# A change to a kernel

A Trainium2 kernel in raw Bass. Each change is traced through the code before it is run; then its result is given, and at the end why.

## The inputs

From the reference program:

~~~python
kernel_name = 'mk_conv_seq_d2_conv_nhwc192_r4_908793'
~~~

The reference program's inputs, by name, type and shape:

~~~text
x: float32 [32, 56, 56, 48]
L0_conv_W1: float32 [16, 48]
L0_conv_b1: float32 [16]
L0_conv_W2: float32 [16, 16]
L0_conv_b2: float32 [16]
L0_conv_mask_token: float32 [8, 16]
L0_conv_Wh: float32 [2304, 16]
L0_conv_bh: float32 [2304]
L0_conv_Wd: float32 [16, 48]
L0_conv_bd: float32 [16]
L0_conv_Wu: float32 [48, 16]
L0_conv_bu: float32 [48]
L1_conv_ln1_g: float32 [48]
L1_conv_ln1_b: float32 [48]
L1_conv_w_qkv: float32 [48, 144]
L1_conv_b_qkv: float32 [144]
L1_conv_bias_table: float32 [169, 6]
L1_conv_w_proj: float32 [48, 48]
L1_conv_b_proj: float32 [48]
L1_conv_ln2_g: float32 [48]
L1_conv_ln2_b: float32 [48]
L1_conv_w_ffn1: float32 [3, 3, 48, 192]
L1_conv_bn1_scale: float32 [192]
L1_conv_bn1_shift: float32 [192]
L1_conv_w_ffn2: float32 [1, 1, 192, 48]
L1_conv_bn2_scale: float32 [48]
L1_conv_bn2_shift: float32 [48]
~~~

## The kernel

This version passes the check below. Parts that the changes do not touch are left out, as marked.

~~~python
from contextlib import ExitStack
import numpy as np
import concourse.bass as bass
from concourse import mybir
F32 = mybir.dt.float32
F32R = mybir.dt.float32r
ALU = mybir.AluOpType
ACT = mybir.ActivationFunctionType
AX = mybir.AxisListType
B, H, W, C = 32, 56, 56, 48
D, M = 16, 8
WS, SHIFT, HEADS = 7, 3, 6
HD = C // HEADS
HID = 4 * C
HA, HB = 128, HID - 128
N = WS * WS
NWC = W // WS
HW = H * W
# ... lines 19 to 22 left out
PAIRS = GI // 2
# ... lines 24 to 27 left out
C1 = H // R1
FIRST = 2
STORES = 5
BO = 64
PP = BO + C
T2 = WS * W
RC = H // WS
CHUNKS = RC * B // 2
QP = BO + N
WD = 2 * BO
VW = 2 * HD + 2
HN = HEADS * N
DUOS = NWC // 2
YW = W + 2
TY = WS * YW
XP = W + SHIFT
# ... lines 44 to 75 left out
def layer0(nc, x, pack, x1s):
    ctx = ExitStack()
    with ctx:
        def sb(name, shape, dtype=F32):
            return ctx.enter_context(nc.sbuf_tensor(name, shape, dtype))
        def sem(name):
            return ctx.enter_context(nc.semaphore(name))
# ... lines 83 to 87 left out
        mid = sb("mid", [128, 2, T1])
        down_hi = sb("down_hi", [128, H + 2, W + 2], F32R)
        down_lo = sb("down_lo", [128, H + 2, W + 2], F32R)
# ... lines 91 to 105 left out
        ps = [ctx.enter_context(nc.psum_tensor(f"pa{i}", [128, 512], F32)) for i in range(8)]
        weights_in = sem("l0_weights_in")
# ... lines 108 to 125 left out
        def cols(c):
            return slice(c * T1, (c + 1) * T1)
        block = ctx.enter_context(nc.Block())
        @block.sync
        def _(sp):
            sp.dma_start(cw[:, :], pack).then_inc(weights_in, 16)
            def load(k, g):
                for part, signal in ((slice(0, FIRST * T1), x_in[k]), (slice(FIRST * T1, HW), x_rest_in[k])):
                    for p in range(PAIRS):
                        sp.dma_start(xt[k][:, p, part], x[bass.ds((g * PAIRS + p) * P1, P1), part]).then_inc(signal, 16)
            def store(k, g):
                wrap = SHIFT * W
                for start, end, chunks in ((0, 3, 3), (3, 5, 5), (5, RC - 1, C1)):
                    sp.wait_ge(x1_done, (g * C1 + chunks) * PAIRS + 1)
                    for p in range(PAIRS):
                        pair = g * PAIRS + p
                        sp.dma_start(x1s[start:end, pair, :, :].rearrange("n c t -> c n t"),
                                     xt[k][:, p, wrap + start * T2:wrap + end * T2].rearrange(
                                         "c (n t) -> c n t", n=end - start)).then_inc(x_out[k], 16)
                        if start == 0:
                            sp.dma_start(x1s[RC - 1, pair, :, T2 - wrap:T2], xt[k][:, p, 0:wrap]).then_inc(x_out[k], 16)
                        if end == RC - 1:
                            sp.dma_start(x1s[RC - 1, pair, :, 0:T2 - wrap], xt[k][:, p, wrap + end * T2:HW]).then_inc(x_out[k], 16)
# ... lines 149 to 159 left out
        def _(pool):
# ... lines 161 to 163 left out
            with pool.Fori(0, GROUPS) as g:
                for c in range(C1):
                    inner = (slice(None), slice(1 + c * R1, 1 + (c + 1) * R1), slice(1, 1 + W))
                    pool.wait_ge(down_hi_set, g * C1 + c + 1)
                    pool.tensor_tensor(down_lo[inner], mid[:, c % 2, :].rearrange("q (r n) -> q r n", r=R1), down_hi[inner],
                                       ALU.subtract).then_inc(down_split, 1)
                for c in range(C1):
                    pool.wait_ge(conv_hi_set, g * C1 + c + 1)
                    pool.tensor_tensor(conv_lo[:, c % 2, :], mid[:, c % 2, :], conv_hi[:, c % 2, :],
                                       ALU.subtract).then_inc(conv_split, 1)
        @block.tensor
        def _(pe):
            pe.wait_ge(weights_in, 16)
            pe.wait_ge(wu_set, 1)
            with pe.Fori(0, GROUPS // 2) as gg:
                for k in range(2):
# ... lines 180 to 221 left out
                    for c in range(C1 + 1):
# ... lines 223 to 233 left out
                        if c >= 1:
                            pe.wait_ge(conv_split, g * C1 + c)
                            for p in range(PAIRS):
                                if c >= 2:
                                    pe.wait_ge(x1_done, (g * C1 + c - 2) * PAIRS + p + 2)
                                rows = slice(p * P1, (p + 1) * P1)
# ... lines 240 to 244 left out
        def _(act):
            act.wait_ge(weights_in, 16)
            act.wait_ge(pad_zero, 1)
            with act.Fori(0, GROUPS // 2) as gg:
                for k in range(2):
                    g = gg * 2 + k
                    for c in range(C1 + 1):
                        if c < C1:
                            if c >= 2:
                                act.wait_ge(down_split, g * C1 + c - 1)
                            for q in range(2):
                                act.wait_ge(in_mm, (g * C1 + c) * 2 + q + 1)
                                for i in range(2):
                                    rows = slice(64 * q + 32 * i, 64 * q + 32 * i + 32)
                                    ins = act.activation(mid[rows, c % 2, :], ps[2 * (c % 2) + q][64 * i + 32:64 * i + 64, 0:T1],
                                                         ACT.Gelu_apprx_sigmoid, bias=w("bd")[rows, :])
                                ins.then_inc(down_done, 1)
                            act.wait_ge(down_done, (g * C1 + c) * 2 + 2)
                            act.activation(down_hi[:, 1 + c * R1:1 + (c + 1) * R1, 1:1 + W],
                                           mid[:, c % 2, :].rearrange("q (r n) -> q r n", r=R1), ACT.Copy).then_inc(down_hi_set, 1)
# ... lines 265 to 271 left out
                    for c in range(C1):
# ... lines 273 to 275 left out
                        act.activation(mid[:, c % 2, :], ps[c % 2][:, 0:T1], ACT.Gelu_apprx_sigmoid).then_inc(gelu_done, 1)
                        act.wait_ge(gelu_done, g * C1 + c + 1)
                        act.activation(conv_hi[:, c % 2, :], mid[:, c % 2, :], ACT.Copy).then_inc(conv_hi_set, 1)
        @block.vector
        def _(dve):
            dve.engine_nop().then_inc(x1_done, 1)
            dve.wait_ge(weights_in, 16)
# ... lines 283 to 285 left out
            with dve.Fori(0, GROUPS // 2) as gg:
                for k in range(2):
                    g = gg * 2 + k
                    for c in range(C1 + 2):
                        if c < C1:
                            if c >= 2:
                                dve.wait_ge(w2_done, g * C1 + c - 1)
                            for q in range(2):
                                dve.wait_ge(down_done, (g * C1 + c) * 2 + q + 1)
                                for i in range(2):
                                    rows = slice(64 * q + 32 * i, 64 * q + 32 * i + 32)
                                    ins = dve.tensor_scalar(hidden[rows, c % 2, :], ps[2 * (c % 2) + q][64 * i:64 * i + 32, 0:T1],
                                                            w("b1")[rows, :], 0.0, op0=ALU.add, op1=ALU.max)
                                ins.then_inc(relu_done, 1)
# ... lines 300 to 334 left out
                    for i in range(GI):
                        ins = dve.tensor_scalar(cwt_hi[:, :, i, :], cw_hi[:, :, :], image[:, i:i + 1], None, op0=ALU.mult)
                    ins.then_inc(cwt_hi_set, 1)
                    dve.wait_ge(cw_lo_set, g + 1)
                    for i in range(GI):
                        ins = dve.tensor_scalar(cwt_lo[:, :, i, :], cw_lo[:, :, :], image[:, i:i + 1], None, op0=ALU.mult)
                    ins.then_inc(cwt_set, 1)
# ... lines 342 to 347 left out
def attention(nc, x1s, pack, x2s, ys):
    ctx = ExitStack()
    with ctx:
        def sb(name, shape, dtype=F32):
            return ctx.enter_context(nc.sbuf_tensor(name, shape, dtype))
        def sem(name):
            return ctx.enter_context(nc.semaphore(name))
# ... lines 355 to 358 left out
        xin = [sb(f"xin{a}", [PP, WS, XP]) for a in range(2)]
        xres = [sb(f"xres{a}", [PP, WS, W]) for a in range(2)]
# ... lines 361 to 370 left out
        on = [sb(f"on{a}", [QP, NWC, C]) for a in range(2)]
        ot = sb("ot", [PP, WS, W])
        xo = [sb(f"xo{a}", [PP, WS, W]) for a in range(2)]
        xc2, sq2, lnv2, rstd2 = sb("xc2", [PP, T2]), sb("sq2", [PP, T2]), sb("lnv2", [PP, T2]), sb("rstd2", [PP, T2])
        y = [sb(f"y{a}", [PP, WS, YW]) for a in range(2)]
# ... lines 376 to 380 left out
        weights_in, xin_zeroed, zeroed, vones_set = sem("at_weights_in"), sem("xin_zeroed"), sem("at_zeroed"), sem("vones_set")
# ... lines 382 to 407 left out
        def each_chunk(body):
            split = (RC - 1) * pairs // 2
# ... lines 410 to 413 left out
            for low, start, end in ((0, EDGE, split), (1, split, last - EDGE)):
                with body.engine.Fori(start, end) as m:
                    body(m * 2, m, 0, low)
                    body(m * 2 + 1, m, 1, low)
# ... lines 418 to 424 left out
        def windows(ap):
            return ap.rearrange("c (r w k) -> c w r k", r=WS, w=NWC)
# ... lines 427 to 432 left out
        def _(sp):
            sp.dma_start(cw[:, :], pack).then_inc(weights_in, 16)
            def load(n, a):
                for i in range(2):
                    sp.dma_start(xin[a][BO * i:BO * i + C, :, 0:W],
                                 x1s[n, C * i:C * i + C, :].rearrange("c (r n) -> c r n", r=WS)).then_inc(x_in[a], 16)
            def load_residual(n, a):
                for i in range(2):
                    sp.dma_start(xres[a][BO * (1 - i):BO * (1 - i) + C, :, :],
                                 x1s[n, C * i:C * i + C, :].rearrange("c (r n) -> c r n", r=WS)).then_inc(xres_in[a], 16)
            def store_x2(n, a):
                sp.wait_ge(x2_set, n + 1)
                for i in range(2):
                    sp.dma_start(x2s[n, C * i:C * i + C, :].rearrange("c (r n) -> c r n", r=WS),
                                 xo[a][BO * (1 - i):BO * (1 - i) + C, :, :]).then_inc(x2_out[a], 16)
            def store_y(n, a):
                sp.wait_ge(y_set, n + 1)
                for i in range(2):
                    sp.dma_start(ys[n, C * i:C * i + C, :].rearrange("c (r n) -> c r n", r=WS),
                                 y[a][BO * i:BO * i + C, :, :]).then_inc(y_out[a], 16)
            def body(n, m, a, low):
# ... lines 454 to 479 left out
        def _(pool):
            for a in range(2):
                ins = pool.memset(xin[a][:, :, :], 0.0)
            ins.then_inc(xin_zeroed, 1)
# ... lines 484 to 486 left out
            ins = pool.memset(sq2[:, :], 0.0)
            ins.then_inc(zeroed, 1)
            pool.wait_ge(weights_in, 16)
            for a in range(2):
                ins = pool.tensor_copy(vs[a][:, :, 2 * HD:VW],
                                       w("couple").unsqueeze(1).to_broadcast([2 * N, 2 * NWC * (HEADS // 2), 2]))
            ins.then_inc(vones_set, 1)
            def shift(n, d):
# ... lines 495 to 498 left out
            def keys(a, wins):
                for win in wins:
                    ins = pool.tensor_tensor(kex[a][:, win, :, :],
                                             ks[:, win, :].unsqueeze(1).to_broadcast([PP, HEADS, N]),
                                             w("head").unsqueeze(2).to_broadcast([PP, HEADS, N]), ALU.mult)
                    if win % 2 == 1:
                        ins.then_inc(kex_set, 1)
# ... lines 506 to 515 left out
            def normalize2(n, m, a):
# ... lines 517 to 519 left out
                pool.tensor_tensor(y[a][:, :, 1:1 + W], xc2[:, :].rearrange("c (r n) -> c r n", r=WS),
                                   rstd2[:, :].rearrange("c (r n) -> c r n", r=WS), ALU.mult).then_inc(ymul_done, 1)
            def body(n, m, a, low):
# ... lines 523 to 526 left out
                shift(n, 1)
                if has(n, 1):
                    keys(1 - a, range(2, NWC))
                shift(n, 3)
# ... lines 531 to 541 left out
        def _(pe):
            pe.wait_ge(weights_in, 16)
# ... lines 544 to 551 left out
            def straight(bank, weights, moving, i):
                rows = slice(BO * i, BO * i + C)
                wide = slice(0, BO) if i == 0 else slice(BO, PP)
                return pe.matmul(bank[wide, 0:T2], weights[rows, wide], moving[rows], start=True, stop=True)
            def crossed(bank, weights, moving, i):
                rows = slice(BO * i, BO * i + C)
# ... lines 558 to 560 left out
            def scores(n, d, a):
# ... lines 562 to 567 left out
                for u in range(2):
                    for img in range(2):
                        win, group = 2 * d + u, slice(BO * img, BO * img + C)
# ... lines 571 to 573 left out
            def transposes(n, d):
# ... lines 575 to 578 left out
                for i in range(2):
                    for j in range(HEADS // 2):
                        part = slice(j * 2 * N, (j + 1) * 2 * N)
# ... lines 582 to 606 left out
            def queries_and_projection(n, first, second):
                if first:
# ... lines 609 to 614 left out
                for i in range(2):
                    if first:
# ... lines 617 to 619 left out
                if first:
# ... lines 621 to 630 left out
            def value_rows(n):
# ... lines 632 to 638 left out
                for win in range(NWC):
                    for img in range(2):
                        rows = slice(BO * img, BO * img + C)
# ... lines 642 to 645 left out
            def centers(n, first, second, a):
                if first:
# ... lines 648 to 652 left out
                for i in range(2):
                    if first:
                        mc = straight(ps_m[:, 0, :], w("center"), xin[a][:, :, SHIFT:XP], i)
                    if second:
                        m2 = crossed(ps_m[:, 1, :], w("center"), xo[a], i)
                if first:
# ... lines 659 to 661 left out
            def variances(n, first, second):
                if first:
# ... lines 664 to 669 left out
                for i in range(2):
                    if first:
# ... lines 672 to 674 left out
                if first:
# ... lines 676 to 678 left out
            def body(n, m, a, low):
# ... lines 680 to 705 left out
            for i in range(2):
                mm = straight(ps_m[:, 0, :], w("center"), xin[0][:, :, SHIFT:XP], i)
# ... lines 708 to 716 left out
            for i in range(2):
                mm = straight(ps_m[:, 0, :], w("center"), xin[1][:, :, SHIFT:XP], i)
# ... lines 719 to 738 left out
        def _(act):
            act.preload_act_table_set("natural_log_exp_and_others")
            def wrap(n, m, a):
                act.wait_ge(x_in[a], m * 32 + 32)
                act.activation(xin[a][:, :, W:XP], xin[a][:, :, 0:SHIFT], ACT.Copy).then_inc(wrapped, 1)
# ... lines 744 to 767 left out
            def outputs(n):
# ... lines 769 to 771 left out
                act.activation(ot[:, :, :].rearrange("c r (w k) -> c w r k", w=NWC),
                               ps_k[0:PP, 0:T2].rearrange("c (w r k) -> c w r k", w=NWC, r=WS), ACT.Copy).then_inc(ot_set, 1)
# ... lines 774 to 808 left out
            def body(n, m, a, low):
# ... lines 810 to 840 left out
            act.wait_ge(weights_in, 16)
# ... lines 842 to 870 left out
        def _(dve):
# ... lines 872 to 876 left out
            dve.wait_ge(weights_in, 16)
# ... lines 878 to 895 left out
            def add_tables(n, d, low):
# ... lines 897 to 899 left out
                dve.tensor_tensor(s_sb[d][:, :, :], ps_s[0:QP, :, 0:HN],
                                  bias[:, low, int(d == DUOS - 1), :].unsqueeze(1).to_broadcast([QP, 2, HN]),
# ... lines 902 to 907 left out
            def shift(n, d):
# ... lines 909 to 912 left out
            def normalize(n):
# ... lines 914 to 916 left out
                dve.tensor_tensor(h[:, :, 0, :].rearrange("c w (r k) -> c w r k", r=WS), windows(xc[:, :]), windows(rstd[:, :]),
# ... lines 918 to 924 left out
                    dve.wait_ge(ot_mm, n - 1)
                dve.tensor_tensor(on[a][:, 4 * half:4 * half + 4, :].rearrange("q w (j i d) -> q (w j) i d", j=HEADS // 2, i=2),
                                  part[:, :, 0:2 * HD].rearrange("q g (i d) -> q g i d", i=2),
                                  rden[half][:, :].rearrange("q (g i) -> q g i", i=2).unsqueeze(3).to_broadcast(
                                      [QP, 4 * (HEADS // 2), 2, HD]), ALU.mult).then_inc(o_set, 1)
            def residual(n, m, a):
                dve.wait_ge(proj_mm, n + 1)
                dve.wait_ge(xres_in[a], m * 32 + 32)
                if has(n, -2):
                    dve.wait_ge(x2_out[a], m * 32)
                rolled = ps_m[0:PP, 1, 0:T2].rearrange("c (r n) -> c r n", r=WS)
                cut = W - SHIFT
                dve.scalar_tensor_tensor(out=xo[a][:, :, SHIFT:W], in0=rolled[:, :, 0:cut], scalar=bps[:, 0:1],
                                         in1=xres[a][:, :, SHIFT:W], op0=ALU.add, op1=ALU.add)
                dve.scalar_tensor_tensor(out=xo[a][:, :, 0:SHIFT], in0=rolled[:, :, cut:W], scalar=bps[:, 0:1],
                                         in1=xres[a][:, :, 0:SHIFT], op0=ALU.add, op1=ALU.add).then_inc(x2_set, 1)
            def value_rows(n, a):
                dve.wait_ge(v_mm, n + 1)
                if has(n, -2):
                    dve.wait_ge(pv_mm, n * 2 - 2)
                blocks = NWC * (HEADS // 2)
                dve.tensor_tensor(vs[a][:, :, 0:2 * HD].rearrange("q (i g) c -> q i g c", i=2),
                                  ps_m[0:2 * N, :, 0:NWC * C].rearrange("q i (g c) -> q i g c", g=blocks),
                                  w("own").unsqueeze(1).unsqueeze(1).to_broadcast([2 * N, 2, blocks, 2 * HD]),
                                  ALU.mult).then_inc(v_set, 1)
            def body(n, m, a, low):
                before2, before, after, _ = has(n, -2), has(n, -1), has(n, 1), has(n, 2)
                if after:
                    normalize(n + 1)
                add_tables(n, 0, low)
                row_max(n, 0)
                shift(n, 0)
                if before2:
                    residual(n - 2, m - 1, a)
                if before:
                    outputs(n - 1, 0, 1 - a)
                add_tables(n, 1, low)
                row_max(n, 1)
                if before:
                    outputs(n - 1, 1, 1 - a)
                add_tables(n, 2, low)
                row_max(n, 2)
                if after:
                    value_rows(n + 1, 1 - a)
                shift(n, 2)
                add_tables(n, 3, low)
                row_max(n, 3)
            normalize(0)
            dve.wait_ge(vones_set, 1)
            value_rows(0, 0)
            body.engine = dve
            each_chunk(body)
            n = CHUNKS
            outputs(n - 1, 0, 1)
            residual(n - 2, CHUNKS // 2 - 1, 0)
            outputs(n - 1, 1, 1)
            residual(n - 1, CHUNKS // 2 - 1, 1)
def feed_forward(nc, x2s, ys, pack, out):
    ctx = ExitStack()
    with ctx:
        def sb(name, shape, dtype=F32):
            return ctx.enter_context(nc.sbuf_tensor(name, shape, dtype))
        def sem(name):
            return ctx.enter_context(nc.semaphore(name))
        rest = 128 - 2 * C
        LOOP = 4
        quad = LOOP * C1
        cw = sb("cw3", [128, PACK3.width])
        wa_hi, wa_lo = sb("wa_hi", [128, 3, HA], F32R), sb("wa_lo", [128, 3, HA], F32R)
        wb_hi, wb_lo = sb("wb_hi", [PP, HA], F32R), sb("wb_lo", [PP, HA], F32R)
        wf_a, wf_b = sb("wf_a", [HA, PP], F32R), sb("wf_b", [2 * HB, PP], F32R)
        ya = [sb(f"ya{a}", [128, H * YW]) for a in range(2)]
        yb = [sb(f"yb{a}", [BO, H * YW]) for a in range(2)]
        ya_hi, ya_lo = sb("ya_hi", [128, H * YW], F32R), sb("ya_lo", [128, H * YW], F32R)
        yb_sp = sb("yb_sp", [PP, H * YW], F32R)
        xr = [sb(f"xr{a}", [C, HW]) for a in range(2)]
        hid_a = sb("hid_a", [HA, 2, T1])
        hid_a_hi, hid_a_lo = sb("hid_a_hi", [HA, 4, T1], F32R), sb("hid_a_lo", [HA, 4, T1], F32R)
        hid_b = sb("hid_b", [2 * HB, 2, T1])
        hid_b_sp = sb("hid_b_sp", [2 * HB, 4, T1], F32R)
# ... lines 1005 to 1011 stand in the diff
        out_done = [sem(f"out_done{a}") for a in range(2)]
        ya_hi_set, yb_hi_set, y_a_set, y_b_set = sem("ya_hi_set"), sem("yb_hi_set"), sem("y_a_set"), sem("y_b_set")
        a_mm, b_mm = sem("a_mm"), sem("b_mm")
        gelu_a_done, gelu_b_done, a_hi_set, b_hi_set = sem("gelu_a_done"), sem("gelu_b_done"), sem("a_hi_set"), sem("b_hi_set")
        a_lo_set, b_lo_set = sem("a_lo_set"), sem("b_lo_set")
        f_mm, f_half_added, shift_added, result = sem("f_mm"), sem("f_half_added"), sem("shift_added"), sem("result")
        Y_DMAS, X_DMAS = 9, 3
        LAST = B * C1 - 1
        def w(name):
            return PACK3.at(cw, name)
        def started(t, n):
            return not isinstance(t, int) or t >= n
        def strip(c):
            return slice(c * R1 * YW, (c + 1) * R1 * YW)
        def each_quad(engine, slots):
            slots(0, False)
# ... lines 1028 to 1059 stand in the diff
                sp.dma_start(xr[a][:, edge:edge + mid].rearrange("c (n t) -> c n t", n=RC - 1),
# ... lines 1061 to 1078 stand in the diff
                load_x(pair + 1, a)
            with sp.Fori(0, B // LOOP - 1) as m:
                for k in range(LOOP):
                    ahead(m, k)
            for k in range(LOOP - 2):
                ahead(B // LOOP - 1, k)
            for a in range(2):
                sp.wait_ge(result, (B - 2 + a) * C1 + C1)
                sp.dma_start(out[B - 2 + a, :, :], xr[a][:, :]).then_inc(out_done[a], 16)
            for a in range(2):
                sp.wait_ge(out_done[a], B // 2 * 16)
        @block.gpsimd
        def _(pool):
# ... lines 1092 to 1098 stand in the diff
                if started(t, C1):
                    pool.wait_ge(a_mm, t - C1 + 1)
                pool.tensor_tensor(ya_lo[:, strip(c)], ya[a][:, strip(c)], ya_hi[:, strip(c)], ALU.subtract).then_inc(y_a_set, 1)
            def hidden_lo(t, T):
                pool.wait_ge(a_hi_set, t + 1)
                if started(t, 4):
                    pool.wait_ge(f_mm, t - 3)
                pool.tensor_tensor(hid_a_lo[:, T % 4, :], hid_a[:, T % 2, :], hid_a_hi[:, T % 4, :], ALU.subtract).then_inc(a_lo_set, 1)
            def slots(m, last):
                for T in range(quad):
                    t = m * quad + T
                    if not last or T + 2 < quad:
                        split_lo(t + 2, (T + 2) % quad)
                    if started(t, 1):
                        hidden_lo(t - 1, (T - 1) % quad)
            for t in range(2):
                split_lo(t, t)
            each_quad(pool, slots)
            hidden_lo(LAST, quad - 1)
        @block.tensor
        def _(pe):
            def pixels(tile, c, kw):
                return tile.rearrange("q (r n) -> q r n", r=H)[:, c * R1:(c + 1) * R1, kw:kw + W]
            def convolve_b(m, t, T):
                for i in range(2):
                    a = (T + i) // C1 % 2
                    if i == 0 or (T + i) % C1 == 0:
                        loads = (m * LOOP + (T + i) // C1) // 2 + 1 if isinstance(m, int) else m * (LOOP // 2) + (T + i) // C1 // 2 + 1
                        pe.wait_ge(ya_in[a], loads * (Y_DMAS * 16))
                        pe.wait_ge(yb_in[a], loads * (Y_DMAS * 16))
                pair = T // 2
                if started(t, 4):
                    pe.wait_ge(gelu_b_done, m * (quad // 2) + pair - 1)
                by_column = w("wa").rearrange("q (k m) -> q k m", k=3)
                for tap in range(4):
                    for i in range(2):
                        a, c = (T + i) // C1 % 2, (T + i) % C1
                        bank = ps_b[pair % 2][HB * i:HB * i + HB, 0:T1]
                        if tap < 3:
                            mm = pe.matmul(bank, by_column[:, tap, HA:HID], pixels(ya[a][:, :], c, tap), start=tap == 0, stop=False)
                        else:
                            mm = pe.matmul(bank, w("wb")[0:C, HA:HID], pixels(yb[a][0:C, :], c, 0), start=False, stop=True)
                mm.then_inc(b_mm, 1)
            def convolve_a(t, T):
                c = T % C1
                pe.wait_ge(y_a_set, t + 1)
                pe.wait_ge(y_b_set, t + 1)
                if started(t, 4):
                    pe.wait_ge(gelu_a_done, t - 3)
                bank = ps_a[T % 4]
                for kw in range(3):
                    for i, (weights, image) in enumerate(((wa_hi, ya_hi), (wa_hi, ya_lo), (wa_lo, ya_hi))):
                        pe.matmul(bank[:, 0:T1], weights[:, kw, :], pixels(image[:, :], c, kw), start=kw == 0 and i == 0, stop=False)
                pe.matmul(bank[:, 0:T1], wb_hi[:, :], pixels(yb_sp[:, :], c, 0), start=False, stop=False)
                pe.matmul(bank[:, 0:T1], wb_lo[:, :], pixels(yb_sp[:, :], c, 0), start=False, stop=True).then_inc(a_mm, 1)
            def feed_back(t, T):
                pe.wait_ge(b_lo_set, t + 1)
                pe.wait_ge(a_lo_set, t + 1)
                if started(t, 2):
                    pe.wait_ge(result, t - 1)
                bank = ps_f[T % 2]
                pe.matmul(bank[0:PP, 0:T1], wf_a[:, :], hid_a_hi[:, T % 4, :], start=True, stop=False)
                pe.matmul(bank[0:C, 0:T1], wf_a[:, 0:C], hid_a_lo[:, T % 4, :], start=False, stop=False)
                pe.matmul(bank[0:PP, 0:T1], wf_b[:, :], hid_b_sp[:, T % 4, :], start=False, stop=True).then_inc(f_mm, 1)
            def slots(m, last):
                for T in range(quad):
                    t = m * quad + T
                    if T % 2 == 0:
                        convolve_b(m, t, T)
                    convolve_a(t, T)
                    if started(t, 2):
                        feed_back(t - 2, (T - 2) % quad)
            pe.wait_ge(weights_in, 16)
            pe.wait_ge(w_lo_set, 4)
            each_quad(pe, slots)
            feed_back(LAST - 1, quad - 2)
            feed_back(LAST, quad - 1)
        @block.scalar
        def _(act):
            def hidden_a(t, T):
                act.wait_ge(a_mm, t + 1)
                if started(t, 2):
                    act.wait_ge(a_lo_set, t - 1)
                act.activation(hid_a[:, T % 2, :], ps_a[T % 4][:, 0:T1], ACT.Gelu, bias=w("t1a"), scale=w("s1a")).then_inc(gelu_a_done, 1)
                act.wait_ge(gelu_a_done, t + 1)
                if started(t, 4):
                    act.wait_ge(f_mm, t - 3)
                act.activation(hid_a_hi[:, T % 4, :], hid_a[:, T % 2, :], ACT.Copy).then_inc(a_hi_set, 1)
            def gelu_b(m, t, T):
                pair = T // 2
                act.wait_ge(b_mm, m * (quad // 2) + pair + 1)
                if started(t, 4):
                    act.wait_ge(b_lo_set, t - 2)
                act.activation(hid_b[:, pair % 2, :], ps_b[pair % 2][:, 0:T1], ACT.Gelu, bias=w("t1b"),
                               scale=w("s1b")).then_inc(gelu_b_done, 1)
            def hidden_b(m, t, T):
                half = slice(HB * (T % 2), HB * (T % 2) + HB)
                act.wait_ge(gelu_b_done, m * (quad // 2) + T // 2 + 1)
                if started(t, 4):
                    act.wait_ge(f_mm, t - 3)
                act.activation(hid_b_sp[half, T % 4, :], hid_b[half, T // 2 % 2, :], ACT.Copy).then_inc(b_hi_set, 1)
            def add_shift(m, T):
                a, c = T // C1 % 2, T % C1
                cols = slice(c * T1, (c + 1) * T1)
                if c == 0:
                    loads = m * (LOOP // 2) + T // C1 // 2 + 1
                    act.wait_ge(x2_in[a], loads * (X_DMAS * 16))
                act.activation(xr[a][:, cols], xr[a][:, cols], ACT.Identity, bias=w("t2")).then_inc(shift_added, 1)
            def slots(m, last):
                for T in range(quad):
                    t = m * quad + T
                    if started(t, 1):
                        hidden_a(t - 1, (T - 1) % quad)
                    if T % 2 == 0:
# ... lines 1213 to 1218 stand in the diff
        @block.vector
# ... lines 1220 to 1227 stand in the diff
            by_column = w("wa").rearrange("q (k m) -> q k m", k=3)
            pairs = ((wa_hi[:, :, :], wa_lo[:, :, :], by_column[:, :, 0:HA]),
                     (wb_hi[:, :], wb_lo[:, :], w("wb")[:, 0:HA]),
                     (wf_a[:, 0:C], wf_a[:, BO:PP], w("wfa")),
                     (wf_b[:, 0:C], wf_b[:, BO:PP], w("wfb")))
            for hi, _, full in pairs:
                dve.tensor_copy(hi, full).then_inc(w_hi_set, 1)
            dve.wait_ge(w_hi_set, 4)
            for hi, lo, full in pairs:
                dve.tensor_tensor(lo, full, hi, ALU.subtract).then_inc(w_lo_set, 1)
            def split(m, t, T):
                a, c = T // C1 % 2, T % C1
                if c == 0:
                    loads = m * (LOOP // 2) + T // C1 // 2 + 1
                    dve.wait_ge(ya_in[a], loads * (Y_DMAS * 16))
                    dve.wait_ge(yb_in[a], loads * (Y_DMAS * 16))
                if started(t, C1):
                    dve.wait_ge(a_mm, t - C1 + 1)
                px = strip(c)
                dve.tensor_copy(ya_hi[:, px], ya[a][:, px]).then_inc(ya_hi_set, 1)
                dve.tensor_copy(yb_sp[0:BO, px], yb[a][:, px]).then_inc(yb_hi_set, 1)
                dve.wait_ge(yb_hi_set, t + 1)
                dve.tensor_tensor(yb_sp[BO:PP, px], yb[a][0:C, px], yb_sp[0:C, px], ALU.subtract).then_inc(y_b_set, 1)
            def hidden_lo(t, T):
                half = slice(HB * (T % 2), HB * (T % 2) + HB)
                other = slice(HB * (1 - T % 2), HB * (1 - T % 2) + HB)
                dve.wait_ge(b_hi_set, t + 1)
                if started(t, 4):
                    dve.wait_ge(f_mm, t - 3)
                dve.tensor_tensor(hid_b_sp[other, T % 4, :], hid_b[half, T // 2 % 2, :], hid_b_sp[half, T % 4, :],
                                  ALU.subtract).then_inc(b_lo_set, 1)
            def add_result(t, T):
                a, c = T // C1 % 2, T % C1
                cols = slice(c * T1, (c + 1) * T1)
                dve.wait_ge(shift_added, t + 1)
                dve.wait_ge(f_mm, t + 1)
                dve.scalar_tensor_tensor(out=xr[a][:, cols], in0=ps_f[T % 2][0:C, 0:T1], scalar=w("s2"),
                                         in1=xr[a][:, cols], op0=ALU.mult, op1=ALU.add).then_inc(f_half_added, 1)
                dve.wait_ge(f_half_added, t + 1)
                dve.scalar_tensor_tensor(out=xr[a][:, cols], in0=ps_f[T % 2][BO:PP, 0:T1], scalar=w("s2"),
                                         in1=xr[a][:, cols], op0=ALU.mult, op1=ALU.add).then_inc(result, 1)
            def slots(m, last):
                for T in range(quad):
                    t = m * quad + T
                    if not last or T + 2 < quad:
                        split(m + (T + 2) // quad, t + 2, (T + 2) % quad)
                    if started(t, 3):
                        add_result(t - 3, (T - 3) % quad)
                    if started(t, 1):
                        hidden_lo(t - 1, (T - 1) % quad)
            for t in range(2):
                split(0, t, t)
            each_quad(dve, slots)
            add_result(LAST - 2, quad - 3)
            hidden_lo(LAST, quad - 1)
            add_result(LAST - 1, quad - 2)
            add_result(LAST, quad - 1)
def program(nc, x, pack1, pack2, pack3, out):
    scratch = (RC, B // 2, 2 * C, T2)
    x1s = nc.dram_tensor("x1_chunks", scratch, F32, kind="Internal").ap()
    x2s = nc.dram_tensor("x2_chunks", scratch, F32, kind="Internal").ap()
    ys = nc.dram_tensor("y_chunks", (RC, B // 2, 2 * C, TY), F32, kind="Internal").ap()
    def chunks(s):
        return s.rearrange("n p c t -> (n p) c t")
    layer0(nc, x, pack1, x1s)
    attention(nc, chunks(x1s), pack2, chunks(x2s), chunks(ys))
    feed_forward(nc, x2s, ys, pack3, out)
def packed_layer0(W1, b1, W2, b2, mask_token, Wh, bh, Wd, bd, Wu, bu):
    w1d = np.zeros((2, C, 2, 2, D), np.float32)
    wu = np.zeros((GI, D, PAIRS, 2, C), np.float32)
    w2 = np.zeros((GI, D, GI, D), np.float32)
    mt = np.zeros((GI, D, GI, M), np.float32)
    for i in range(GI):
        p, a = divmod(i, 2)
        wu[i, :, p, a, :] = Wu.T
        w2[i, :, i, :] = W2.T
        mt[i, :, i, :] = mask_token.T
    for a in range(2):
        w1d[a, :, 0, a, :] = W1.T
        w1d[a, :, 1, a, :] = Wd.T
# ... lines 1308 to 1329 left out
def packed_attention(ln1_g, ln1_b, w_qkv, b_qkv, bias_table, w_proj, b_proj, ln2_g, ln2_b):
    r, c = (v.reshape(-1) for v in np.meshgrid(np.arange(WS), np.arange(WS), indexing="ij"))
    place = (r[:, None] - r[None, :] + WS - 1) * (2 * WS - 1) + (c[:, None] - c[None, :] + WS - 1)
    rel = bias_table[place].transpose(0, 2, 1)
    cut = WS - SHIFT
# ... lines 1335 to 1349 left out
    third = [slice(i * C, (i + 1) * C) for i in range(3)]
# ... lines 1351 to 1360 left out
def packed_feed_forward(w_ffn1, bn1_scale, bn1_shift, w_ffn2, bn2_scale, bn2_shift):
    rest = 128 - 2 * C
    taps = w_ffn1.transpose(1, 0, 2, 3)
    wa = taps.reshape(3, 3 * C, HID)[:, 0:128].transpose(1, 0, 2)
    wb = both(taps[:, 2, rest:].reshape(C, HID))
# ... lines 1366 to 1371 left out
def kernel(x, **weights):
# ... lines 1373 to 1390 left out
    return np.ascontiguousarray(result.results[0]["out"].transpose(0, 2, 1)).reshape(B, H, W, C)
~~~

## The check

Each version is built for the chip and then run in the instruction-level simulator with its race detector on. The run must end, and the outputs must be finite and agree with the reference within bounds. A version can fail by a data race, a semaphore race, a deadlock, NaN or inf, wrong values, a read of memory that it has not written, or a refusal by the build. The simulator fills memory that was never written with NaN and refuses most reads of bytes that still belong to an earlier tile. The race detector takes semaphore waits and drains, with what follows from them, as order. Queue order serves between TensorE's matmuls and transposes, except in the row-tile case below; on another engine it does not order a compute instruction's write after an earlier compute instruction's read, whatever the distance. It also counts as data races, when nothing orders them, two engines on one PSUM bank and 32-partition quadrant, reads included; two matmuls from different row tiles of one tiling mode into one bank and quadrant; and two Pool instructions in which different Q7 cores both read or both write the same 16 partitions, the cores being counted from each operand's start partition. A wait on an engine's compute instruction covers its earlier compute instructions. Most reads of SBUF or PSUM bytes last written under another tensor's name are refused, padding included.

## Change 1, to the kernel above

~~~diff
--- before.py
+++ after.py
@@ -1005,7 +1005,8 @@
         ps_a = [ctx.enter_context(nc.psum_tensor(f"ps_a{i}", [128, 512], F32)) for i in range(4)]
         ps_b = [ctx.enter_context(nc.psum_tensor(f"ps_b{i}", [128, 512], F32)) for i in range(2)]
         ps_f = [ctx.enter_context(nc.psum_tensor(f"ps_f{i}", [128, 512], F32)) for i in range(2)]
-        weights_in, ya_zeroed, yb_zeroed = sem("ff_weights_in"), sem("ya_zeroed"), sem("yb_zeroed")
+        weights_in, ya_zeroed = sem("ff_weights_in"), sem("ya_zeroed")
+        yb_zeroed = [sem(f"yb_zeroed{a}") for a in range(2)]
         w_hi_set, w_lo_set = sem("w_hi_set"), sem("w_lo_set")
         ya_in, yb_in = [sem(f"ya_in{a}") for a in range(2)], [sem(f"yb_in{a}") for a in range(2)]
         x2_in = [sem(f"x2_in{a}") for a in range(2)]
@@ -1028,32 +1029,32 @@
             with engine.Fori(1, B // LOOP - 1) as m:
                 slots(m, False)
             slots(B // LOOP - 1, True)
+        def load_rows(queue, pair, a, tile, first, channels, shift, move, signal):
+            count = channels.stop - channels.start
+            src = ys[:, pair, a * C + channels.start:a * C + channels.stop, :]
+            mid = (RC - 1) * WS
+            to = (SHIFT + 1 - shift) * YW - move
+            queue.dma_start(tile[first:first + count, to:to + mid * YW].rearrange("c (n t) -> c n t", n=RC - 1),
+                         src[0:RC - 1, :, :].rearrange("n c t -> c n t")).then_inc(signal, 16)
+            low = H - SHIFT - mid - (1 if shift == 0 else 0)
+            to += mid * YW
+            queue.dma_start(tile[first:first + count, to:to + low * YW], src[RC - 1, :, 0:low * YW]).then_inc(signal, 16)
+            skip = 1 if shift == 2 else 0
+            start = (H - SHIFT - mid + skip) * YW + move
+            size = (SHIFT - skip) * YW - move
+            to = (skip + 1 - shift) * YW
+            queue.dma_start(tile[first:first + count, to:to + size], src[RC - 1, :, start:start + size]).then_inc(signal, 16)
+        def load_ya(queue, pair, a):
+            load_rows(queue, pair, a, ya[a], 0, slice(0, C), 0, 0, ya_in[a])
+            load_rows(queue, pair, a, ya[a], C, slice(0, C), 1, 0, ya_in[a])
+            load_rows(queue, pair, a, ya[a], 2 * C, slice(0, rest), 2, 0, ya_in[a])
+        def load_yb(queue, pair, a):
+            for kw in range(3):
+                load_rows(queue, pair, a, yb[a], kw * (C - rest), slice(rest, C), 2, kw, yb_in[a])
         block = ctx.enter_context(nc.Block())
         @block.sync
         def _(sp):
             sp.dma_start(cw[:, :], pack).then_inc(weights_in, 16)
-            def load_rows(pair, a, tile, first, channels, shift, move, signal):
-                count = channels.stop - channels.start
-                src = ys[:, pair, a * C + channels.start:a * C + channels.stop, :]
-                mid = (RC - 1) * WS
-                to = (SHIFT + 1 - shift) * YW - move
-                sp.dma_start(tile[first:first + count, to:to + mid * YW].rearrange("c (n t) -> c n t", n=RC - 1),
-                             src[0:RC - 1, :, :].rearrange("n c t -> c n t")).then_inc(signal, 16)
-                low = H - SHIFT - mid - (1 if shift == 0 else 0)
-                to += mid * YW
-                sp.dma_start(tile[first:first + count, to:to + low * YW], src[RC - 1, :, 0:low * YW]).then_inc(signal, 16)
-                skip = 1 if shift == 2 else 0
-                start = (H - SHIFT - mid + skip) * YW + move
-                size = (SHIFT - skip) * YW - move
-                to = (skip + 1 - shift) * YW
-                sp.dma_start(tile[first:first + count, to:to + size], src[RC - 1, :, start:start + size]).then_inc(signal, 16)
-            def load_ya(pair, a):
-                load_rows(pair, a, ya[a], 0, slice(0, C), 0, 0, ya_in[a])
-                load_rows(pair, a, ya[a], C, slice(0, C), 1, 0, ya_in[a])
-                load_rows(pair, a, ya[a], 2 * C, slice(0, rest), 2, 0, ya_in[a])
-            def load_yb(pair, a):
-                for kw in range(3):
-                    load_rows(pair, a, yb[a], kw * (C - rest), slice(rest, C), 2, kw, yb_in[a])
             def load_x(pair, a):
                 src = x2s[:, pair, a * C:(a + 1) * C, :]
                 mid, edge = (RC - 1) * T2, SHIFT * W
@@ -1061,18 +1062,16 @@
                              src[0:RC - 1, :, :].rearrange("n c t -> c n t")).then_inc(x2_in[a], 16)
                 sp.dma_start(xr[a][:, edge + mid:HW], src[RC - 1, :, 0:T2 - edge]).then_inc(x2_in[a], 16)
                 sp.dma_start(xr[a][:, 0:edge], src[RC - 1, :, T2 - edge:T2]).then_inc(x2_in[a], 16)
-            sp.wait_ge(ya_zeroed, 1)
-            sp.wait_ge(yb_zeroed, 1)
             for a in range(2):
-                load_ya(0, a)
-                load_yb(0, a)
+                sp.wait_ge(ya_zeroed, a + 1)
+                load_ya(sp, 0, a)
                 load_x(0, a)
             def ahead(m, k):
                 a = k % 2
                 pair, chunks = m * 2 + k // 2, m * quad + k * C1 + C1
                 sp.wait_ge(a_mm, chunks)
-                load_ya(pair + 1, a)
-                load_yb(pair + 1, a)
+                load_ya(sp, pair + 1, a)
+                load_yb(sp, pair + 1, a)
                 sp.wait_ge(result, chunks)
                 sp.dma_start(out[m * LOOP + k, :, :], xr[a][:, :]).then_inc(out_done[a], 16)
                 sp.wait_ge(out_done[a], pair * 16 + 16)
@@ -1092,7 +1091,7 @@
             for a in range(2):
                 for row in (0, H - 1):
                     ins = pool.memset(ya[a][:, row * YW:(row + 1) * YW], 0.0)
-            ins.then_inc(ya_zeroed, 1)
+                ins.then_inc(ya_zeroed, 1)
             def split_lo(t, T):
                 a, c = T // C1 % 2, T % C1
                 pool.wait_ge(ya_hi_set, t + 1)
@@ -1213,6 +1212,9 @@
                         gelu_b(m, t, T)
                     hidden_b(m, t, T)
                     add_shift(m, T)
+            for a in range(2):
+                act.wait_ge(yb_zeroed[a], 1)
+                load_yb(act, 0, a)
             act.wait_ge(weights_in, 16)
             each_quad(act, slots)
             hidden_a(LAST, quad - 1)
@@ -1220,8 +1222,7 @@
         def _(dve):
             for a in range(2):
                 dve.memset(yb[a][:, (H - 1) * YW - 2:], 0.0)
-                ins = dve.memset(yb[a][BO // 2:BO, 0:(H - 1) * YW - 2], 0.0)
-            ins.then_inc(yb_zeroed, 1)
+                dve.memset(yb[a][BO // 2:BO, 0:(H - 1) * YW - 2], 0.0).then_inc(yb_zeroed[a], 1)
             dve.memset(wf_a[:, C:BO].bitcast(F32), 0.0)
             dve.memset(wf_b[:, C:BO].bitcast(F32), 0.0)
             dve.wait_ge(weights_in, 16)
~~~

### Trace

1. The hunks, in order.
 - Semaphores: `ya_zeroed` stays single, and `yb_zeroed` becomes a list of two, `yb_zeroed0` and `yb_zeroed1`.
 - `load_rows`, `load_ya` and `load_yb` move out of the sync block and take a `queue`. The tiles are `ya`, `yb`, the source is `ys`, and the signals are `ya_in`, `yb_in`.
 - The sync prologue drops both single waits. It waits `ya_zeroed >= a + 1` before each `load_ya(sp, 0, a)` and no longer issues the first `load_yb`. `ahead` passes `sp`.
 - Pool: `ins.then_inc(ya_zeroed, 1)` is indented into the `a` loop.
 - Scalar: before `act.wait_ge(weights_in, 16)` it waits `yb_zeroed[a]` and issues `load_yb(act, 0, a)`.
 - Vector: each `a` increments its own `yb_zeroed[a]` on the second memset.

2. Is the moved helper still the same transfer? `rest` = 128 - 96 = 32 and YW = 58, so `load_yb` makes three calls of three DMAs. Destination rows are 0-15, 16-31 and 32-47. With shift 2 and move kw, mid = 49 rows. The first DMA lands at 116 - kw for 49*58 columns and ends at 2958 - kw. The second has low = 56 - 3 - 49 = 4 rows and ends at 3190 - kw. The third writes columns 0 to 116 - kw, from source column 290 + kw up to 406 = 7*58. Columns 0 to 3190 - kw are covered once each, and the memset covers 3188 onward. For kw = 2 the DMAs end exactly at 3188. Nothing is left unwritten in rows 0-47, and rows 48-63 come from the memset of rows 32-63. The bodies match the removed lines except for `queue`, and all closures (`rest`, `ys`, `yb_in`) are defined before the helpers run.

3. Is a plain DMA from the ACT queue legal? These are fp32 copies from DRAM to SBUF, without cast or accumulate. The Trainium skill's DMA page gives SP and ACT as the HWDGE pair, so the operand and the engine fit. Only dim 0 of the SBUF side steps partitions. The ACT call uses pair 0, a constant; the register expression `pair + 1` is used only by SP inside its own loop. Closed.

4. Pool zeroing. For a = 0, rows 0 and 55 of `ya[0]` are memset and the second memset increments to 1; for a = 1 the count reaches 2. SP waits 1 before writing `ya[0]` and 2 before writing `ya[1]`. Can the value 1 be met by the wrong increment? Both come from one engine in program order, and a wait on an instruction covers its earlier ones, so 1 implies both memsets of `ya[0]`. `ya_zeroed` reaches 2, the largest value waited for. Closed.

5. Vector zeroing. `dve.memset(yb[a][:, (H - 1) * YW - 2:], 0.0)` comes first, then the memset of rows 32-63 over columns 0 to 3188 with `.then_inc(yb_zeroed[a], 1)`. The two regions do not overlap. ACT's wait for 1 on its own semaphore covers both memsets of that `a`, so columns 3188-3189, which kw = 0 also writes, are written in order. ACT waits before both `load_yb` calls, and the memsets have no wait ahead of them in the printed block, so no cycle arises. ACT then proceeds to `weights_in`, which SP raises independently of ACT.

6. Did SP's dropped wait on `yb_zeroed` protect anything else? SP's first write to `yb` is now `load_yb(sp, pair + 1, a)` in `ahead`, after `sp.wait_ge(a_mm, chunks)`. For m = 0, k = 0, with R1 = 8 and C1 = 7 taken from T1 fitting one bank, chunks = 7. Chunk 6's `a_mm` follows `y_b_set` at 7, which follows the DVE reads of `yb[0]`. It also follows `convolve_b` at T = 6, earlier on the PE. Both follow `yb_in[0] >= 144`, hence ACT's DMAs, hence the memsets. The order is transitive.

7. Semaphore race: `yb_in[a]` now has two queues incrementing it, nine DMAs from ACT and later nine from SP per load. Could SP's second load fill the count of a wait for 144? The skill warns that two DMAs in flight on one semaphore can do this. For a = 0, DVE waits 144 in `split(0, 0, 0)` and PE waits 144 in `convolve_b` at T = 0. SP's increments come only after `a_mm >= 7`, which lies after both waits, so 9 * 16 has wholly arrived first. For a = 1, PE waits at T = 6 with i = 1 (T + i = 7, loads 1), and DVE at `split` of chunk 7. SP waits `a_mm >= 14`. PE's chunk 7 must pass both first. Middle trip, m = 1, k = 0: chunks = 35, pair = 2, SP loads pair 3. The waits on `yb_in[0]` for pair 2 need loads = 3, that is 432, and are passed before `a_mm` reaches 35. Last: `ahead(B // LOOP - 1, 1)` loads pair 15, the 16th load, with count 2304. Totals per semaphore are unchanged, since ACT's nine replace SP's nine. Closed.

8. Reads of zeroed bytes. DVE copies `yb[a][:, px]` on rows 0-63, including its own memset. A DVE read after a DVE write needs a wait or an explicit drain; here it is a wait: memset, `yb_zeroed[a]`, ACT issue, `yb_in[a]`, the DVE wait in `split`. That chain stands for both values of a. For `ya`, Pool memset, `ya_zeroed`, SP issue, `ya_in`, DVE and PE. PE reads `yb[a][0:C]` only after `yb_in`. No reader used the old ordering of `yb_in` after `ya_zeroed`, because each also waits `ya_in`.

9. The riskiest new access: ACT reads `ys` in DRAM, which attention's SP wrote in `store_y` with `y_out`. Before, SP itself read it. The end of attention's sync block is left out. The wait for `y_out` cannot stand in the printed sync prologue here, which had none, and SP queue order alone does not order a DMA's read after an earlier DMA's write. So completion was settled before this block in the passing program. Does that reach ACT? ACT's own wait on `yb_zeroed` only ties it to DVE. The edge is the close of attention's `nc.Block()`: its context closes first, before tiles and semaphores are released. The printed feed-forward code already starts with unguarded accesses on several engines (SP's `cw` load, DVE's `yb` memsets, Pool's `ya` memsets) in memory released by attention. DVE's memsets have no wait ahead of them in the printed block, so a join of all engines at the block boundary is likely what the code is built on. The same join orders ACT. The unseen lines keep a small doubt.

10. Remaining places. `load_x(0, a)` is unchanged and has no zeroed region. The 18 ACT DMAs touch neither `xr` nor PSUM. One more semaphore against the 256 on the core, of which some are reserved, is small. SP and ACT write different tiles during the prologue. ACT's first wait in `slots` for `b_mm` is unaffected, since a DMA issue does not wait for its data.

11. Weighing. No certain fault appears. The riskiest access is ACT's read of `ys`, closed by the block boundary that the other unguarded first accesses also need. Next is the shared `yb_in`, closed by `sp.wait_ge(a_mm, chunks)`. The forecast is a pass.

Verdict before the run: it passes the check (chance of passing: 90 in 100).

### Result

The version passed the check. It also gave the right result on a Trainium2 chip.

## Why change 1 passed

A near version failed with a data race:

~~~text
RaceCondition: Serialization hazard (Pool instruction with Q7 core 0 writing SBUF partitions 32-47 then Pool instruction with Q7 core 2 writing SBUF partitions 32-47): the earlier instruction is Pool instruction #1617 and engine Pool is only synchronized with Pool instructions through #1616 when the current instruction issues; two Q7 cores both reading, or both writing, the same 16 SBUF partitions at the same time can corrupt data and hang the Pool engine (seen on trn2 hardware). Make the Pool engine wait for the earlier instruction's completion before it issues the current one.
Earlier instruction:
[cut]
~~~

From that version to this one:

~~~diff
--- before.py
+++ after.py
@@ -1008,5 +1008,4 @@
         weights_in, ya_zeroed = sem("ff_weights_in"), sem("ya_zeroed")
         yb_zeroed = [sem(f"yb_zeroed{a}") for a in range(2)]
-        yb_pad_zeroed = sem("yb_pad_zeroed")
         w_hi_set, w_lo_set = sem("w_hi_set"), sem("w_lo_set")
         ya_in, yb_in = [sem(f"ya_in{a}") for a in range(2)], [sem(f"yb_in{a}") for a in range(2)]
@@ -1094,7 +1093,4 @@
                     ins = pool.memset(ya[a][:, row * YW:(row + 1) * YW], 0.0)
                 ins.then_inc(ya_zeroed, 1)
-            pool.memset(yb[1][:, (H - 1) * YW - 2:], 0.0).then_inc(yb_pad_zeroed, 1)
-            pool.wait_ge(yb_pad_zeroed, 1)
-            pool.memset(yb[1][BO // 2:BO, 0:(H - 1) * YW - 2], 0.0).then_inc(yb_zeroed[1], 1)
             def split_lo(t, T):
                 a, c = T // C1 % 2, T % C1
@@ -1225,6 +1221,7 @@
         @block.vector
         def _(dve):
-            dve.memset(yb[0][:, (H - 1) * YW - 2:], 0.0)
-            dve.memset(yb[0][BO // 2:BO, 0:(H - 1) * YW - 2], 0.0).then_inc(yb_zeroed[0], 1)
+            for a in range(2):
+                dve.memset(yb[a][:, (H - 1) * YW - 2:], 0.0)
+                dve.memset(yb[a][BO // 2:BO, 0:(H - 1) * YW - 2], 0.0).then_inc(yb_zeroed[a], 1)
             dve.memset(wf_a[:, C:BO].bitcast(F32), 0.0)
             dve.memset(wf_b[:, C:BO].bitcast(F32), 0.0)
~~~

The change splits the zeroing of `yb` into one semaphore per image and moves the first `load_yb` to the scalar queue. The place most easily broken is the zeroing itself. Two memsets per image start at different partitions: `dve.memset(yb[a][:, (H - 1) * YW - 2:], 0.0)` at 0 and `dve.memset(yb[a][BO // 2:BO, 0:(H - 1) * YW - 2], 0.0).then_inc(yb_zeroed[a], 1)` at 32. Here both run on the vector engine, which has no Q7 cores, and write disjoint columns. `act.wait_ge(yb_zeroed[a], 1)` on the second covers the first.

The near version did the `yb[1]` pair on Pool. By the rule of the check the cores count from the operand's start partition, so a memset from 0 has core 2 on partitions 32-47, and one from 32 has core 0 there. The message names core 0 first and core 2 second. Inside the printed `yb` pair, core 2 comes first and `pool.wait_ge(yb_pad_zeroed, 1)` orders it. The likely pair is therefore the memset of `yb[1]` from 32, which no Pool wait covers before the first `split_lo`, followed by a Pool instruction from partition 0, such as the `ya_lo` subtract in `split_lo`. The message, as cut, does not name the second instruction.

The shared `yb_in` holds because `sp.wait_ge(a_mm, chunks)` precedes SP's later loads.

The trace in hindsight. The forecast was right. Steps 5, 7 and 8 decided it: the wait on `yb_zeroed[a]`, the count of `yb_in`, and the chain from memset to reader. Recounted: 9 * 16 = 144, 3 * 144 = 432, 16 * 144 = 2304; the destination columns end at 2958 - kw and 3190 - kw. Step 9 rested on left-out lines, the end of attention's sync block, and on an inferred join at `nc.Block()`; the pass settles for the simulator that ACT's read of `ys` is ordered, without showing which line orders it. Step 6 took R1 = 8, whose line is left out, from the bank limit, and so C1 = 7 by the printed `C1 = H // R1`. The trace named the engine of each memset, but did not discuss what the start partitions of the `yb` memsets would do on Pool, the point on which the near version failed.

To carry over. When memsets of a tile are moved to Pool, compare each one's start partition with the Pool instructions before and after it: different starts put different Q7 cores on any 16 partitions that both instructions cover, and where both read or both write them, the pair needs a Pool wait or an explicit drain between. When a DMA moves to another queue, recheck every wait on its shared semaphore.
